# A change to a kernel

A Trainium2 kernel in Tile for eight cores. Each change is traced through the code before it is run; then its result is given, and at the end why.

## The inputs

From the reference program:

~~~python
kernel_name = 'mk_xattn_ffn_d1_seqx_r2_265ded'
~~~

The reference program's inputs, by name, type and shape, before any split over the cores:

~~~text
x: bfloat16 [2, 2048, 512]
ctx_768: bfloat16 [2, 77, 384]
L0_xattn_norm_g: bfloat16 [512]
L0_xattn_norm_b: bfloat16 [512]
L0_xattn_tnorm_g: bfloat16 [384]
L0_xattn_tnorm_b: bfloat16 [384]
L0_xattn_Wq: bfloat16 [512, 512]
L0_xattn_bq: bfloat16 [512]
L0_xattn_Wk: bfloat16 [384, 512]
L0_xattn_bk: bfloat16 [512]
L0_xattn_Wv: bfloat16 [384, 512]
L0_xattn_bv: bfloat16 [512]
L0_ffn_U1: bfloat16 [512, 128]
L0_ffn_V1: bfloat16 [128, 2048]
L0_ffn_b1: bfloat16 [2048]
L0_ffn_U2: bfloat16 [2048, 128]
L0_ffn_V2: bfloat16 [128, 512]
L0_ffn_b2: bfloat16 [512]
~~~

## The kernel

This version passes the check below.

~~~python
import ml_dtypes
import numpy as np
import concourse.bass as bass
from concourse import mybir
from concourse.libnrt import PhysicalAddress, get_dma_mask_from_physical, logical_to_physical_core_id
BF = mybir.dt.bfloat16
F32 = mybir.dt.float32
AX = mybir.AxisListType
ALU = mybir.AluOpType
AF = mybir.ActivationFunctionType
ENG = mybir.EngineType
H, HD, N, D, L = 16, 32, 77, 512, 384
EPS = 1e-5
PAIRS = 2
TOK = 256
def input_shard_spec():
    return {"x": ("core_a", ("core_b", "hbm"), None), "ctx_768": ("core_a", None, None)}
def _route(arm):
    rank = arm.logical % 8
    root = logical_to_physical_core_id((arm.logical - rank) % 128, arm.node_id_4 & 1, trn_type="TRN2")
    return rank, PhysicalAddress.from_phys(root), get_dma_mask_from_physical(arm.pa.phys % 128, root)
def _arrivals(arm):
    me = arm.pa.phys % 128
    n = 0
    for r in range(1, 8):
        src = logical_to_physical_core_id((arm.logical + r) % 128, arm.node_id_4 & 1, trn_type="TRN2")
        n += bin(get_dma_mask_from_physical(src, me)).count("1")
    return n
def _consts():
    sel = np.zeros((4, HD, 4, N), np.float32)
    for g in range(4):
        sel[:, g, g, :] = -1.0
    return np.eye(128, dtype=np.float32).astype(ml_dtypes.bfloat16), sel.reshape(128, 4 * N).astype(ml_dtypes.bfloat16)
def kernel(tc, ins, outs):
    nc = tc.nc
    out = outs[0]
    x = ins["x"]
    ctx = ins["ctx_768"]
    w = {k.replace("L0_xattn_", "").replace("L0_ffn_", "f_"): v for k, v in ins.items()}
    of = out.rearrange("b (c i p) d -> p (b c) i d", p=128, i=4)
    ident_c, sel_c = _consts()
    cst_d = nc.inline_tensor(ident_c, name="kconsts")
    sel_d = nc.inline_tensor(sel_c, name="kconsts2")
    with (
        tc.sbuf_pool(name="const", bufs=1) as cp,
        tc.sbuf_pool(name="work", bufs=2) as wp,
        tc.sbuf_pool(name="small", bufs=6) as sp,
        tc.psum_pool(name="psS", bufs=2) as ps_s,
        tc.psum_pool(name="psB", bufs=4) as ps_b,
        tc.psum_pool(name="psY", bufs=2) as ps_y,
    ):
        x_sb = [cp.tile([128, D], BF, name=f"x{i}") for i in range(4)]
        vec1 = cp.tile([22, 128], BF, name="vec1")
        vec2 = cp.tile([16, 128], BF, name="vec2")
        where = {"norm_g": (vec1, 0), "norm_b": (vec1, 4), "tnorm_g": (vec1, 8), "tnorm_b": (vec1, 11), "bq": (vec1, 14), "bk": (vec1, 18), "f_b1": (vec2, 0)}
        def load_vec(eng, nm):
            v, r = where[nm]
            n = w[nm].shape[0] // 128
            eng.dma_start(out=v[r:r + n, :], in_=w[nm].rearrange("(a b) -> a b", b=128))
        ctx_sb = cp.tile([N, L], BF, name="ctx")
        cst = cp.tile([128, 128], BF, name="cst")
        ident = cst[:]
        wk = cp.tile([128, 3, D], BF, name="wk")
        wq = cp.tile([128, 4, D], BF, name="wq")
        wv = cp.tile([128, 3, D], BF, name="wv")
        sel = cp.tile([128, 4, N], BF, name="sel")
        bv = cp.tile([1, D], BF, name="bv")
        u1 = cp.tile([128, 4, 128], BF, name="u1")
        v1 = cp.tile([128, 2048], BF, name="v1")
        u2 = cp.tile([128, 16, 128], BF, name="u2")
        v2 = cp.tile([128, D], BF, name="v2")
        b2 = cp.tile([128, D], BF, name="b2")
        zero = cp.tile([128, D], BF, name="zero")
        mhalf = cp.tile([128, 3], F32, name="mhalf")
        ones = cp.tile([1, 128], BF, name="ones")
        kT = cp.tile([128, 4, N], BF, name="kT")
        mx = [cp.tile([128, 128], BF, name=f"mx{i}") for i in range(4)]
        xnT = [cp.tile([128, 4, TOK], BF, name=f"xnT{j}") for j in range(PAIRS)]
        xh = [cp.tile([128, D], BF, name=f"xh{i}") for i in range(4)]
        qTs = [cp.tile([128, 4, TOK], BF, name=f"qT{j}") for j in range(PAIRS)]
        ch = cp.tile([N, L], BF, name="ch")
        va = cp.tile([N, H, HD + 1], BF, name="va")
        cT = cp.tile([128, 3, N], BF, name="cT")
        vcol1 = cp.tile([128, 22], F32, name="vcol1")
        vcol2 = cp.tile([128, 16], F32, name="vcol2")
        x1 = [cp.tile([128, D], BF, name=f"x1_{i}") for i in range(4)]
        xb = [cp.tile([128, D], F32, name=f"xb{i}") for i in range(4)]
        mT = [cp.tile([128, TOK], BF, name=f"mT{j}") for j in range(PAIRS)]
        eT = [cp.tile([N, H, TOK], BF, name=f"eT{j}") for j in range(PAIRS)]
        b1z = cp.tile([128, 2048], BF, name="b1z")
        onesq = cp.tile([128, 128], BF, name="onesq")
        u1c = cp.tile([128, 4, 128], BF, name="u1c")
        mean = cp.tile([128, 128], BF, name="mean")
        x1T = [cp.tile([128, 4, 128], BF, name=f"x1T{i}") for i in range(4)]
        pr = [cp.tile([128, 128], BF, name=f"pr{i}") for i in range(4)]
        pT = [cp.tile([128, 128], BF, name=f"pT{i}") for i in range(4)]
        gT = [cp.tile([128, 16, 128], BF, name=f"g{i}") for i in range(4)]
        qF = [cp.tile([128, 128], BF, name=f"qF{i}") for i in range(4)]
        obuf = [cp.tile([128, D], BF, name=f"o{i}") for i in range(4)]
        recv = [cp.tile([128, 8, D], BF, name=f"recv{i}") for i in range(4)]
        def col(nm, k):
            v, r = where[nm]
            return (vcol1 if v is vec1 else vcol2)[:, r + k:r + k + 1]
        def loads():
            sy, ac, po = nc.sync, nc.scalar, nc.gpsimd
            def xl(eng, i):
                eng.dma_start(out=x_sb[i][:], in_=x[0, i * 128:(i + 1) * 128, :])
            xl(sy, 0)
            ac.dma_start(out=ctx_sb[:], in_=ctx[0])
            xl(sy, 1)
            ac.dma_start(out=cst[:], in_=cst_d[:, :])
            load_vec(sy, "norm_g")
            load_vec(sy, "norm_b")
            load_vec(ac, "tnorm_g")
            load_vec(ac, "tnorm_b")
            load_vec(po, "bq")
            load_vec(po, "bk")
            po.dma_start(out=wk[:], in_=w["Wk"].rearrange("(k p) d -> p k d", p=128))
            sy.dma_start(out=wq[:], in_=w["Wq"].rearrange("(k p) d -> p k d", p=128))
            xl(sy, 2)
            xl(sy, 3)
            load_vec(sy, "f_b1")
            sy.dma_start(out=wv[:], in_=w["Wv"].rearrange("(k p) d -> p k d", p=128))
            sy.dma_start(out=bv[:], in_=w["bv"].rearrange("(o d) -> o d", o=1))
            sy.dma_start(out=sel[:].rearrange("p a n -> p (a n)"), in_=sel_d[:, :])
            sy.dma_start(out=u1[:], in_=w["f_U1"].rearrange("(k p) r -> p k r", p=128))
            sy.dma_start(out=v1[:], in_=w["f_V1"][:, :])
            sy.dma_start(out=b2[:], in_=w["f_b2"][:].partition_broadcast(128))
            sy.dma_start(out=u2[:], in_=w["f_U2"].rearrange("(k p) r -> p k r", p=128))
            sy.dma_start(out=v2[:], in_=w["f_V2"][:, :])
        def setup():
            nc.vector.memset(zero[:], 0.0)
            nc.vector.memset(mhalf[:], -0.5)
            nc.vector.memset(ones[:], 1.0)
            nc.vector.memset(mean[:], -1.0 / D)
            nc.vector.memset(va[:], 1.0)
            for i in range(4):
                nc.vector.memset(mx[i][:], 0.0)
        def gelu_table():
            nc.scalar.activation(dummy[:], mhalf[:, 0:1], AF.Gelu_apprx_tanh)
        dummy = cp.tile([128, 1], F32, name="dummy")
        def setup2():
            nc.scalar.activation(dummy[:], mhalf[:, 0:1], AF.Exp)
            busy(10)
        def busy(n):
            wu = ps_s.tile([128, D], F32, tag="s", name="wu")
            for r in range(n):
                nc.tensor.matmul(wu[:], lhsT=zero[:, 0:128], rhs=zero[:], start=True, stop=True)
        def ln_stats(srcs, p, ab):
            n = len(srcs)
            st = sp.tile([128, 3, 6], F32, tag="st", name="st")
            mv = sp.tile([128, 3, 2], F32, tag="mv", name="mv")
            ve = sp.tile([128, 3], F32, tag="ve", name="ve")
            rs = sp.tile([128, 3], F32, tag="rs", name="rs")
            for i, src in enumerate(srcs):
                nc.vector.bn_stats(out=st[:p[i], i, :], in_=src)
            for i in range(n):
                nc.vector.bn_aggr(out=mv[:p[i], i, :], in_=st[:p[i], i, :])
            nc.vector.tensor_scalar(ve[:p[0], 0:n], mv[:p[0], 0:n, 1], ab[0], ab[1], op0=ALU.mult, op1=ALU.add)
            nc.gpsimd.tensor_tensor(rs[:p[0], 0:n], ve[:p[0], 0:n], mhalf[:p[0], 0:n], op=ALU.pow)
            return [(mv[:p[i], i, 0:1], rs[:p[i], i:i + 1]) for i in range(n)]
        def ln_apply(dst, src, mr, eng=None):
            mu, rs = mr
            (eng or nc.vector).tensor_scalar(dst, src, mu, rs, op0=ALU.subtract, op1=ALU.mult)
        XAB = (1.0 + EPS, EPS * EPS)
        def vectors1():
            vps = ps_s.tile([128, 1024], BF, tag="s")
            nc.tensor.transpose(vps[:, 0:22], vec1[:], ident[0:22, 0:22])
            nc.vector.tensor_copy(vcol1[:], vps[:, 0:22])
        def vectors2():
            vps = ps_s.tile([128, 1024], BF, tag="s")
            nc.tensor.transpose(vps[:, 0:16], vec2[:], ident[0:16, 0:16])
            nc.scalar.copy(vcol2[:], vps[:, 0:16])
        def xT(j, act):
            for kk in range(2):
                ps = ps_y.tile([128, 4, TOK], BF, tag="y", name="xps")
                for t in range(2):
                    for k in range(2):
                        nc.tensor.transpose(ps[:, k, t * 128:(t + 1) * 128], xh[2 * j + t][:, (2 * kk + k) * 128:(2 * kk + k + 1) * 128], ident)
                for k in range(2 * kk, 2 * kk + 2):
                    if kk in act:
                        nc.scalar.activation(xnT[j][:, k, :], ps[:, k % 2, :], AF.Identity, bias=col("norm_b", k), scale=col("norm_g", k))
                    else:
                        nc.vector.tensor_scalar(xnT[j][:, k, :], ps[:, k % 2, :], col("norm_g", k), col("norm_b", k), op0=ALU.mult, op1=ALU.add)
        def q_proj(j, g, eng):
            if j == 0:
                ps = ps_b.tile([128, TOK], F32, tag="b", name="qps")
            else:
                ps = ps_y.tile([128, TOK], F32, tag="y", name="qps")
            for k in range(4):
                nc.tensor.matmul(ps[:], lhsT=wq[:, k, g * 128:(g + 1) * 128], rhs=xnT[j][:, k, :], start=(k == 0), stop=(k == 3))
            if eng is nc.scalar:
                nc.scalar.activation(qTs[j][:, g, :], ps[:], AF.Identity, bias=col("bq", g), scale=1.0)
            else:
                nc.vector.tensor_scalar(qTs[j][:, g, :], ps[:], col("bq", g), None, op0=ALU.add)
        def ctx_T():
            cps = ps_y.tile([128, 8, 128], BF, tag="y")
            for k in range(3):
                nc.tensor.transpose(cps[:, k, 0:N], ch[:, k * 128:(k + 1) * 128], ident[0:N, 0:N])
            for k in range(3):
                nc.vector.tensor_scalar(cT[:, k, :], cps[:, k, 0:N], col("tnorm_g", k), col("tnorm_b", k), op0=ALU.mult, op1=ALU.add)
        def k_proj():
            kps = ps_y.tile([128, 4, 128], F32, tag="y", name="kps")
            for g in range(4):
                for k in range(3):
                    nc.tensor.matmul(kps[:, g, 0:N], lhsT=wk[:, k, g * 128:(g + 1) * 128], rhs=cT[:, k, :], start=(k == 0), stop=(k == 2))
            nc.vector.tensor_tensor(kT[:], kps[:, :, 0:N], vcol1[:, 18:22].unsqueeze(2).broadcast_to([128, 4, N]), op=ALU.add)
        def v_proj():
            vp = ps_y.tile([128, D], F32, tag="y", name="vp")
            for k in range(3):
                nc.tensor.matmul(vp[0:N], lhsT=cT[:, k, :], rhs=wv[:, k, :], start=(k == 0), stop=False)
            nc.tensor.matmul(vp[0:N], lhsT=ones[:, 0:N], rhs=bv[:], start=False, stop=True)
            nc.vector.tensor_copy(va[:, :, 0:HD], vp[0:N].rearrange("p (h d) -> p h d", d=HD))
        def s_max(j, t, rg, warm=True):
            r = slice(HD * rg, HD * rg + HD)
            ps = ps_s.tile([128, 4, N], F32, tag="s", name="sps")
            if warm:
                nc.tensor.matmul(ps[:].rearrange("p g n -> p (g n)"), lhsT=zero[:, 0:128], rhs=zero[:, 0:4 * N], start=True, stop=True)
            for g in range(4):
                nc.tensor.matmul(ps[:, g, :], lhsT=qTs[j][r, g, t * 128:(t + 1) * 128], rhs=kT[r, g, :], start=True, stop=True)
            nc.vector.reduce_max(out=mx[2 * j + t][:, HD * rg:HD * rg + 4], in_=ps[:], axis=AX.X)
        def max_T(j):
            mp = ps_s.tile([128, 1024], BF, tag="s", name="mp")
            for t in range(2):
                nc.tensor.transpose(mp[:, t * 128:(t + 1) * 128], mx[2 * j + t][:], ident)
            nc.vector.tensor_copy(mT[j][:], mp[:, 0:TOK])
        def scores_exp(j, hf, rp):
            rgs = (2 * rp, 2 * rp + 1)
            ps = [ps_b.tile([128, 2, TOK], F32, tag="b", name="stps") for _ in rgs]
            for gi in range(2):
                g = 2 * hf + gi
                for q, rg in enumerate(rgs):
                    r = slice(HD * rg, HD * rg + HD)
                    nc.tensor.matmul(ps[q][0:N, gi, :], lhsT=kT[r, g, :], rhs=qTs[j][r, g, :], start=True, stop=False)
                for q, rg in enumerate(rgs):
                    r = slice(HD * rg, HD * rg + HD)
                    nc.tensor.matmul(ps[q][0:N, gi, :], lhsT=sel[r, g, :], rhs=mT[j][r, :], start=False, stop=True)
            ev = eT[j][:].rearrange("p (g r) t -> p g r t", r=4)
            for q, rg in enumerate(rgs):
                nc.scalar.activation(ev[:, 2 * hf:2 * hf + 2, rg, :], ps[q][0:N], AF.Exp, scale=float(1.0 / np.sqrt(HD)))
        yps = {}
        def pv(i):
            j, t = i // 2, i % 2
            pool, tg = (ps_s, "s") if i == 3 else (ps_y, "y")
            yps[i] = [pool.tile([128, 8, HD + 1], F32, tag=tg, name=f"yp{hf}") for hf in range(2)]
            for h in range(H):
                nc.tensor.matmul(yps[i][h // 8][:, h % 8, :], lhsT=eT[j][:, h, t * 128:(t + 1) * 128], rhs=va[:, h, :], start=True, stop=True)
        def recip(i):
            ri = sp.tile([128, H], F32, tag="ri", name="ri")
            for hf in range(2):
                nc.vector.reciprocal(out=ri[:, 8 * hf:8 * hf + 8].unsqueeze(2), in_=yps[i][hf][:, :, HD:HD + 1])
            return ri, wp.tile([128, H, HD], BF, tag="ys", name="ys")
        def scale(i, hf, ry):
            ri, ys = ry
            nc.vector.tensor_tensor(ys[:, 8 * hf:8 * hf + 8, :], yps[i][hf][:, :, 0:HD], ri[:, 8 * hf:8 * hf + 8].unsqueeze(2).broadcast_to([128, 8, HD]), op=ALU.mult)
        def resid(i, ry):
            nc.vector.tensor_tensor(x1[i][:], ry[1][:].rearrange("p h d -> p (h d)"), x_sb[i][:], op=ALU.add)
        def residual_bias(i):
            nc.gpsimd.tensor_tensor(xb[i][:], x1[i][:], b2[:], op=ALU.add)
        class Stats:
            def __init__(self, src):
                self.src = src
                self.st = sp.tile([128, 6], F32, tag="st1", name="st1")
                self.mv = sp.tile([128, 2], F32, tag="mv1", name="mv1")
                self.ve = sp.tile([128, 1], F32, tag="ve1", name="ve1")
                self.rs = sp.tile([128, 1], F32, tag="rs1", name="rs1")
            def bn(self):
                nc.vector.bn_stats(out=self.st[:], in_=self.src)
            def aggr(self):
                nc.vector.bn_aggr(out=self.mv[:], in_=self.st[:])
            def rstd(self):
                nc.vector.tensor_scalar(self.ve[:], self.mv[:, 1:2], 1.0, EPS, op0=ALU.mult, op1=ALU.add)
                nc.gpsimd.tensor_tensor(self.rs[:], self.ve[:], mhalf[:, 0:1], op=ALU.pow)
        hps = {}
        def center_u1():
            ps = ps_s.tile([128, 128], F32, tag="s", name="cps1")
            for k in range(4):
                nc.tensor.matmul(ps[:], lhsT=mean[:], rhs=u1[:, k, :], start=(k == 0), stop=(k == 3))
            nc.vector.tensor_tensor(u1c[:], u1[:], ps[:].unsqueeze(1).broadcast_to([128, 4, 128]), op=ALU.add)
        def x1_T(i, eng):
            pool, tg = (ps_s, "s") if i < 2 else (ps_b, "b")
            ps = pool.tile([128, 8, 128], BF, tag=tg, name="hps")
            for k in range(4):
                nc.tensor.transpose(ps[:, k, :], x1[i][:, k * 128:(k + 1) * 128], ident)
            if eng is nc.scalar:
                nc.scalar.copy(x1T[i][:], ps[:, 0:4, :])
            else:
                nc.vector.tensor_copy(x1T[i][:], ps[:, 0:4, :])
        def p_mm(i, st):
            pool, tg = (ps_s, "s") if i < 2 else (ps_b, "b")
            ps = pool.tile([128, 128], F32, tag=tg, name="pps")
            for k in range(4):
                nc.tensor.matmul(ps[:], lhsT=x1T[i][:, k, :], rhs=u1c[:, k, :], start=(k == 0), stop=(k == 3))
            nc.vector.tensor_scalar(pr[i][:], ps[:], st.rs[:], None, op0=ALU.mult)
        qps = {}
        def p_T(i):
            pool, tg = (ps_s, "s") if i < 2 else (ps_b, "b")
            ps = pool.tile([128, 1024], BF, tag=tg, name="pTp")
            nc.tensor.transpose(ps[:, 0:128], pr[i][:], ident)
            nc.vector.tensor_copy(pT[i][:], ps[:, 0:128])
        def v1_gelu(i, q, fold):
            hp = ps_b.tile([128, 4, 128], F32, tag="b", name="hp")
            for f in range(4 * q, 4 * q + 4):
                nc.tensor.matmul(hp[:, f % 4, :], lhsT=v1[:, f * 128:(f + 1) * 128], rhs=pT[i][:], start=True, stop=not fold)
                if fold:
                    nc.tensor.matmul(hp[:, f % 4, :], lhsT=b1z[:, f * 128:(f + 1) * 128], rhs=onesq[:], start=False, stop=True)
            if fold:
                nc.scalar.activation(gT[i][:, 4 * q:4 * q + 4, :], hp[:], AF.Gelu_apprx_tanh)
            else:
                for f in range(4 * q, 4 * q + 4):
                    nc.scalar.activation(gT[i][:, f, :], hp[:, f % 4, :], AF.Gelu_apprx_tanh, bias=col("f_b1", f), scale=1.0)
        def u2_mm(i, q):
            if q == 0:
                qps[i] = ps_y.tile([128, 128], F32, tag="y", name="qp")
            for f in range(4 * q, 4 * q + 4):
                nc.tensor.matmul(qps[i][:], lhsT=u2[:, f, :], rhs=gT[i][:, f, :], start=(f == 0), stop=(f == 15))
        def q_copy(i):
            nc.vector.tensor_copy(qF[i][:], qps[i][:])
        def v2_out(i):
            op = ps_s.tile([128, D], F32, tag="s", name="op")
            nc.tensor.matmul(op[:], lhsT=qF[i][:], rhs=v2[:], start=True, stop=True)
            nc.vector.tensor_tensor(obuf[i][:], op[:], xb[i][:], op=ALU.add)
        with tc.collective(replica_groups=[list(range(8))], shared_outs=[r[:] for r in recv], sems=4) as cc:
            def send(i):
                for arm in tc.SwitchCoreId([ENG.Pool, ENG.SP], n=256):
                    rank, pa, mask = _route(arm)
                    if rank != 0:
                        cc.remote_dma(recv[i][:, rank, :], obuf[i][:], remote_sem=cc.sems[i], pid=pa.pnc, routing_id=pa.rid, dma_engine_mask=mask)
                    else:
                        if i == 0:
                            cc.wait_entry_barrier(synchronizes=[r[:] for r in recv])
                        cc.wait_inc(cc.sems[i], _arrivals(arm), acquire=[recv[i][:]])
                        nc.sync.dma_start(out=of[:, 0, i], in_=obuf[i][:])
                        nc.sync.dma_start(out=of[:, 1:8, i], in_=recv[i][:, 1:8])
            with tc.manual_schedule(engines={ENG.PE, ENG.Activation, ENG.DVE, ENG.Pool, ENG.SP}):
                setup()
                loads()
                setup2()
                n = ln_stats([x_sb[0][:], x_sb[1][:]], (128, 128), XAB)
                nk = ln_stats([ctx_sb[:]], (N,), (1.0, EPS))
                ln_apply(xh[0][:], x_sb[0][:], n[0])
                ln_apply(xh[1][:], x_sb[1][:], n[1])
                vectors1()
                ln_apply(ch[:], ctx_sb[:], nk[0])
                busy(2)
                xT(0, (0,))
                ctx_T()
                busy(3)
                q_proj(0, 0, nc.scalar)
                q_proj(0, 1, nc.scalar)
                n = ln_stats([x_sb[2][:], x_sb[3][:]], (128, 128), XAB)
                nc.gpsimd.memset(onesq[:], 1.0)
                nc.gpsimd.memset(b1z[:], 0.0)
                nc.gpsimd.dma_start(out=b1z[0:1, :], in_=w["f_b1"].rearrange("(o d) -> o d", o=1))
                k_proj()
                q_proj(0, 2, nc.scalar)
                q_proj(0, 3, nc.scalar)
                ln_apply(xh[2][:], x_sb[2][:], n[0])
                ln_apply(xh[3][:], x_sb[3][:], n[1])
                s_max(0, 0, 0)
                s_max(0, 0, 1)
                xT(1, (0, 1))
                s_max(0, 0, 2)
                s_max(0, 0, 3)
                for rg in range(4):
                    s_max(0, 1, rg)
                q_proj(1, 0, nc.scalar)
                q_proj(1, 1, nc.scalar)
                max_T(0)
                q_proj(1, 2, nc.scalar)
                q_proj(1, 3, nc.vector)
                scores_exp(0, 0, 0)
                scores_exp(0, 0, 1)
                s_max(1, 0, 0)
                s_max(1, 0, 1)
                v_proj()
                scores_exp(0, 1, 0)
                s_max(1, 0, 2)
                s_max(1, 0, 3)
                scores_exp(0, 1, 1)
                center_u1()
                for rg in range(4):
                    s_max(1, 1, rg)
                pv(0)
                max_T(1)
                ra = recip(0)
                scale(0, 0, ra)
                scale(0, 1, ra)
                scores_exp(1, 0, 0)
                pv(1)
                scores_exp(1, 0, 1)
                rb = recip(1)
                resid(0, ra)
                sa = Stats(x1[0][:])
                scale(1, 0, rb)
                sa.bn()
                scale(1, 1, rb)
                sa.aggr()
                resid(1, rb)
                sa.rstd()
                x1_T(0, nc.vector)
                scores_exp(1, 1, 0)
                sb = Stats(x1[1][:])
                sb.bn()
                sb.aggr()
                sb.rstd()
                scores_exp(1, 1, 1)
                gelu_table()
                p_mm(0, sa)
                x1_T(1, nc.vector)
                p_T(0)
                p_mm(1, sb)
                vectors2()
                pv(2)
                F = (True, True, False, False)
                v1_gelu(0, 0, F[0])
                p_T(1)
                pv(3)
                v1_gelu(0, 1, F[1])
                residual_bias(0)
                rc = recip(2)
                scale(2, 0, rc)
                scale(2, 1, rc)
                resid(2, rc)
                sc = Stats(x1[2][:])
                sc.bn()
                rd = recip(3)
                sc.aggr()
                scale(3, 0, rd)
                sc.rstd()
                scale(3, 1, rd)
                residual_bias(1)
                seq = [(i, q) for i in range(4) for q in range(4)]
                for n, (i, q) in enumerate(seq):
                    u2_mm(i, q)
                    if q == 3:
                        q_copy(i)
                    if n + 2 < 16:
                        v1_gelu(*seq[n + 2], F[seq[n + 2][1]])
                    if q == 0 and i > 0:
                        v2_out(i - 1)
                        send(i - 1)
                    if n == 0:
                        x1_T(2, nc.vector)
                        resid(3, rd)
                        sd = Stats(x1[3][:])
                        sd.bn()
                        sd.aggr()
                        sd.rstd()
                        residual_bias(2)
                        residual_bias(3)
                    if n == 2:
                        p_mm(2, sc)
                    if n == 3:
                        x1_T(3, nc.vector)
                    if n == 4:
                        p_T(2)
                    if n == 6:
                        p_mm(3, sd)
                    if n == 8:
                        p_T(3)
                v2_out(3)
                send(3)
~~~

## The check

Each version is built for the chip and then run in the instruction-level simulator with its race detector on. The run must end, and the outputs must be finite and agree with the reference within bounds. A version can fail by a data race, a semaphore race, a deadlock, NaN or inf, wrong values, a read of memory that it has not written, or a refusal by the build. The simulator fills memory that was never written with NaN and refuses most reads of bytes that still belong to an earlier tile. Tile gives a tile its slot at its first write; tiles of one tag take their slots in the order in which the code first writes them, while other ready work may be reordered; a deadlock over slots is found when the kernel is built.

## Change 1, to the kernel above

~~~diff
--- before.py
+++ after.py
@@ -50,9 +50,9 @@
         tc.psum_pool(name="psY", bufs=2) as ps_y,
     ):
         x_sb = [cp.tile([128, D], BF, name=f"x{i}") for i in range(4)]
-        vec1 = cp.tile([22, 128], BF, name="vec1")
-        vec2 = cp.tile([16, 128], BF, name="vec2")
-        where = {"norm_g": (vec1, 0), "norm_b": (vec1, 4), "tnorm_g": (vec1, 8), "tnorm_b": (vec1, 11), "bq": (vec1, 14), "bk": (vec1, 18), "f_b1": (vec2, 0)}
+        vec1 = cp.tile([18, 128], BF, name="vec1")
+        vec2 = cp.tile([20, 128], BF, name="vec2")
+        where = {"norm_g": (vec1, 0), "norm_b": (vec1, 4), "tnorm_g": (vec1, 8), "tnorm_b": (vec1, 11), "bq": (vec1, 14), "bk": (vec2, 16), "f_b1": (vec2, 0)}
         def load_vec(eng, nm):
             v, r = where[nm]
             n = w[nm].shape[0] // 128
@@ -72,6 +72,7 @@
         b2 = cp.tile([128, D], BF, name="b2")
         zero = cp.tile([128, D], BF, name="zero")
         mhalf = cp.tile([128, 3], F32, name="mhalf")
+        mone = cp.tile([128, 1], F32, name="mone")
         ones = cp.tile([1, 128], BF, name="ones")
         kT = cp.tile([128, 4, N], BF, name="kT")
         mx = [cp.tile([128, 128], BF, name=f"mx{i}") for i in range(4)]
@@ -81,8 +82,8 @@
         ch = cp.tile([N, L], BF, name="ch")
         va = cp.tile([N, H, HD + 1], BF, name="va")
         cT = cp.tile([128, 3, N], BF, name="cT")
-        vcol1 = cp.tile([128, 22], F32, name="vcol1")
-        vcol2 = cp.tile([128, 16], F32, name="vcol2")
+        vcol1 = cp.tile([128, 18], F32, name="vcol1")
+        vcol2 = cp.tile([128, 20], F32, name="vcol2")
         x1 = [cp.tile([128, D], BF, name=f"x1_{i}") for i in range(4)]
         xb = [cp.tile([128, D], F32, name=f"xb{i}") for i in range(4)]
         mT = [cp.tile([128, TOK], BF, name=f"mT{j}") for j in range(PAIRS)]
@@ -114,12 +115,12 @@
             load_vec(ac, "tnorm_g")
             load_vec(ac, "tnorm_b")
             load_vec(po, "bq")
-            load_vec(po, "bk")
             po.dma_start(out=wk[:], in_=w["Wk"].rearrange("(k p) d -> p k d", p=128))
             sy.dma_start(out=wq[:], in_=w["Wq"].rearrange("(k p) d -> p k d", p=128))
+            load_vec(sy, "bk")
+            load_vec(sy, "f_b1")
             xl(sy, 2)
             xl(sy, 3)
-            load_vec(sy, "f_b1")
             sy.dma_start(out=wv[:], in_=w["Wv"].rearrange("(k p) d -> p k d", p=128))
             sy.dma_start(out=bv[:], in_=w["bv"].rearrange("(o d) -> o d", o=1))
             sy.dma_start(out=sel[:].rearrange("p a n -> p (a n)"), in_=sel_d[:, :])
@@ -132,6 +133,7 @@
             nc.vector.memset(zero[:], 0.0)
             nc.vector.memset(mhalf[:], -0.5)
             nc.vector.memset(ones[:], 1.0)
+            nc.vector.memset(mone[:], -1.0)
             nc.vector.memset(mean[:], -1.0 / D)
             nc.vector.memset(va[:], 1.0)
             for i in range(4):
@@ -142,8 +144,8 @@
         def setup2():
             nc.scalar.activation(dummy[:], mhalf[:, 0:1], AF.Exp)
             busy(10)
-        def busy(n):
-            wu = ps_s.tile([128, D], F32, tag="s", name="wu")
+        def busy(n, late=False):
+            wu = ps_b.tile([128, D], F32, tag="b", name="wu") if late else ps_s.tile([128, D], F32, tag="s", name="wu")
             for r in range(n):
                 nc.tensor.matmul(wu[:], lhsT=zero[:, 0:128], rhs=zero[:], start=True, stop=True)
         def ln_stats(srcs, p, ab):
@@ -162,15 +164,21 @@
         def ln_apply(dst, src, mr, eng=None):
             mu, rs = mr
             (eng or nc.vector).tensor_scalar(dst, src, mu, rs, op0=ALU.subtract, op1=ALU.mult)
+        def ln_apply_act(dst, src, mr):
+            mu, rs = mr
+            nb = sp.tile([128, 1], F32, tag="nb", name="nb")
+            nc.gpsimd.tensor_tensor(nb[:], mu, rs, op=ALU.mult)
+            nc.gpsimd.tensor_tensor(nb[:], nb[:], mone[:], op=ALU.mult)
+            nc.scalar.activation(dst, src, AF.Identity, bias=nb[:], scale=rs)
         XAB = (1.0 + EPS, EPS * EPS)
         def vectors1():
             vps = ps_s.tile([128, 1024], BF, tag="s")
-            nc.tensor.transpose(vps[:, 0:22], vec1[:], ident[0:22, 0:22])
-            nc.vector.tensor_copy(vcol1[:], vps[:, 0:22])
+            nc.tensor.transpose(vps[:, 0:18], vec1[:], ident[0:18, 0:18])
+            nc.vector.tensor_copy(vcol1[:], vps[:, 0:18])
         def vectors2():
             vps = ps_s.tile([128, 1024], BF, tag="s")
-            nc.tensor.transpose(vps[:, 0:16], vec2[:], ident[0:16, 0:16])
-            nc.scalar.copy(vcol2[:], vps[:, 0:16])
+            nc.tensor.transpose(vps[:, 0:20], vec2[:], ident[0:20, 0:20])
+            nc.vector.tensor_copy(vcol2[:], vps[:, 0:20])
         def xT(j, act):
             for kk in range(2):
                 ps = ps_y.tile([128, 4, TOK], BF, tag="y", name="xps")
@@ -183,7 +191,7 @@
                     else:
                         nc.vector.tensor_scalar(xnT[j][:, k, :], ps[:, k % 2, :], col("norm_g", k), col("norm_b", k), op0=ALU.mult, op1=ALU.add)
         def q_proj(j, g, eng):
-            if j == 0:
+            if j == 0 or g >= 2:
                 ps = ps_b.tile([128, TOK], F32, tag="b", name="qps")
             else:
                 ps = ps_y.tile([128, TOK], F32, tag="y", name="qps")
@@ -194,28 +202,26 @@
             else:
                 nc.vector.tensor_scalar(qTs[j][:, g, :], ps[:], col("bq", g), None, op0=ALU.add)
         def ctx_T():
-            cps = ps_y.tile([128, 8, 128], BF, tag="y")
+            cps = ps_s.tile([128, 8, 128], BF, tag="s")
             for k in range(3):
                 nc.tensor.transpose(cps[:, k, 0:N], ch[:, k * 128:(k + 1) * 128], ident[0:N, 0:N])
             for k in range(3):
                 nc.vector.tensor_scalar(cT[:, k, :], cps[:, k, 0:N], col("tnorm_g", k), col("tnorm_b", k), op0=ALU.mult, op1=ALU.add)
         def k_proj():
-            kps = ps_y.tile([128, 4, 128], F32, tag="y", name="kps")
+            kps = ps_s.tile([128, 4, 128], F32, tag="s", name="kps")
             for g in range(4):
                 for k in range(3):
                     nc.tensor.matmul(kps[:, g, 0:N], lhsT=wk[:, k, g * 128:(g + 1) * 128], rhs=cT[:, k, :], start=(k == 0), stop=(k == 2))
-            nc.vector.tensor_tensor(kT[:], kps[:, :, 0:N], vcol1[:, 18:22].unsqueeze(2).broadcast_to([128, 4, N]), op=ALU.add)
+            nc.vector.tensor_tensor(kT[:], kps[:, :, 0:N], vcol2[:, 16:20].unsqueeze(2).broadcast_to([128, 4, N]), op=ALU.add)
         def v_proj():
-            vp = ps_y.tile([128, D], F32, tag="y", name="vp")
+            vp = ps_b.tile([128, D], F32, tag="b", name="vp")
             for k in range(3):
                 nc.tensor.matmul(vp[0:N], lhsT=cT[:, k, :], rhs=wv[:, k, :], start=(k == 0), stop=False)
             nc.tensor.matmul(vp[0:N], lhsT=ones[:, 0:N], rhs=bv[:], start=False, stop=True)
             nc.vector.tensor_copy(va[:, :, 0:HD], vp[0:N].rearrange("p (h d) -> p h d", d=HD))
-        def s_max(j, t, rg, warm=True):
+        def s_max(j, t, rg):
             r = slice(HD * rg, HD * rg + HD)
             ps = ps_s.tile([128, 4, N], F32, tag="s", name="sps")
-            if warm:
-                nc.tensor.matmul(ps[:].rearrange("p g n -> p (g n)"), lhsT=zero[:, 0:128], rhs=zero[:, 0:4 * N], start=True, stop=True)
             for g in range(4):
                 nc.tensor.matmul(ps[:, g, :], lhsT=qTs[j][r, g, t * 128:(t + 1) * 128], rhs=kT[r, g, :], start=True, stop=True)
             nc.vector.reduce_max(out=mx[2 * j + t][:, HD * rg:HD * rg + 4], in_=ps[:], axis=AX.X)
@@ -241,7 +247,7 @@
         yps = {}
         def pv(i):
             j, t = i // 2, i % 2
-            pool, tg = (ps_s, "s") if i == 3 else (ps_y, "y")
+            pool, tg = (ps_s, "s") if i % 2 else (ps_y, "y")
             yps[i] = [pool.tile([128, 8, HD + 1], F32, tag=tg, name=f"yp{hf}") for hf in range(2)]
             for h in range(H):
                 nc.tensor.matmul(yps[i][h // 8][:, h % 8, :], lhsT=eT[j][:, h, t * 128:(t + 1) * 128], rhs=va[:, h, :], start=True, stop=True)
@@ -278,7 +284,7 @@
                 nc.tensor.matmul(ps[:], lhsT=mean[:], rhs=u1[:, k, :], start=(k == 0), stop=(k == 3))
             nc.vector.tensor_tensor(u1c[:], u1[:], ps[:].unsqueeze(1).broadcast_to([128, 4, 128]), op=ALU.add)
         def x1_T(i, eng):
-            pool, tg = (ps_s, "s") if i < 2 else (ps_b, "b")
+            pool, tg = (ps_y, "y") if i < 2 else (ps_b, "b")
             ps = pool.tile([128, 8, 128], BF, tag=tg, name="hps")
             for k in range(4):
                 nc.tensor.transpose(ps[:, k, :], x1[i][:, k * 128:(k + 1) * 128], ident)
@@ -349,38 +355,45 @@
                 q_proj(0, 0, nc.scalar)
                 q_proj(0, 1, nc.scalar)
                 n = ln_stats([x_sb[2][:], x_sb[3][:]], (128, 128), XAB)
+                vectors2()
+                k_proj()
+                q_proj(0, 2, nc.scalar)
+                q_proj(0, 3, nc.scalar)
+                ln_apply_act(xh[2][:], x_sb[2][:], n[0])
+                ln_apply_act(xh[3][:], x_sb[3][:], n[1])
                 nc.gpsimd.memset(onesq[:], 1.0)
                 nc.gpsimd.memset(b1z[:], 0.0)
                 nc.gpsimd.dma_start(out=b1z[0:1, :], in_=w["f_b1"].rearrange("(o d) -> o d", o=1))
-                k_proj()
-                q_proj(0, 2, nc.scalar)
-                q_proj(0, 3, nc.scalar)
-                ln_apply(xh[2][:], x_sb[2][:], n[0])
-                ln_apply(xh[3][:], x_sb[3][:], n[1])
                 s_max(0, 0, 0)
                 s_max(0, 0, 1)
-                xT(1, (0, 1))
+                busy(1, True)
                 s_max(0, 0, 2)
                 s_max(0, 0, 3)
-                for rg in range(4):
-                    s_max(0, 1, rg)
+                xT(1, (0, 1))
+                s_max(0, 1, 0)
+                v_proj()
+                s_max(0, 1, 1)
+                s_max(0, 1, 2)
+                busy(1, True)
+                s_max(0, 1, 3)
                 q_proj(1, 0, nc.scalar)
+                max_T(0)
                 q_proj(1, 1, nc.scalar)
-                max_T(0)
-                q_proj(1, 2, nc.scalar)
+                q_proj(1, 2, nc.vector)
                 q_proj(1, 3, nc.vector)
                 scores_exp(0, 0, 0)
                 scores_exp(0, 0, 1)
+                center_u1()
                 s_max(1, 0, 0)
                 s_max(1, 0, 1)
-                v_proj()
+                s_max(1, 0, 2)
                 scores_exp(0, 1, 0)
-                s_max(1, 0, 2)
                 s_max(1, 0, 3)
+                s_max(1, 1, 0)
                 scores_exp(0, 1, 1)
-                center_u1()
-                for rg in range(4):
-                    s_max(1, 1, rg)
+                s_max(1, 1, 1)
+                s_max(1, 1, 2)
+                s_max(1, 1, 3)
                 pv(0)
                 max_T(1)
                 ra = recip(0)
@@ -392,35 +405,34 @@
                 rb = recip(1)
                 resid(0, ra)
                 sa = Stats(x1[0][:])
+                sa.bn()
                 scale(1, 0, rb)
-                sa.bn()
+                sa.aggr()
                 scale(1, 1, rb)
-                sa.aggr()
-                resid(1, rb)
                 sa.rstd()
                 x1_T(0, nc.vector)
                 scores_exp(1, 1, 0)
+                resid(1, rb)
                 sb = Stats(x1[1][:])
                 sb.bn()
                 sb.aggr()
                 sb.rstd()
+                p_mm(0, sa)
                 scores_exp(1, 1, 1)
                 gelu_table()
-                p_mm(0, sa)
                 x1_T(1, nc.vector)
                 p_T(0)
                 p_mm(1, sb)
-                vectors2()
                 pv(2)
                 F = (True, True, False, False)
                 v1_gelu(0, 0, F[0])
-                p_T(1)
                 pv(3)
                 v1_gelu(0, 1, F[1])
                 residual_bias(0)
                 rc = recip(2)
                 scale(2, 0, rc)
                 scale(2, 1, rc)
+                p_T(1)
                 resid(2, rc)
                 sc = Stats(x1[2][:])
                 sc.bn()
~~~

### Trace

1. Hunks in order.
 - `vec1` goes 22→18 rows and `vec2` 16→20; `bk` moves to `vec2` rows 16-19.
 - New `mone` [128,1] F32; `vcol1` becomes 18 wide, `vcol2` 20 wide.
 - `loads`: `bk` goes from the Pool queue to SP, and `f_b1` loads earlier.
 - `setup`: memset of `mone`.
 - `busy(n, late)`: tag "b" when late.
 - New `ln_apply_act` on Pool and ScalarE, tag "nb".
 - `vectors1`/`vectors2` resized; the `vectors2` copy moves to VectorE.
 - `q_proj` with j=1, g>=2 takes tag "b".
 - `ctx_T` and `k_proj` go from "y" to "s"; `v_proj` goes from "y" to "b".
 - `s_max` loses its zero matmul.
 - `pv(1)` goes from "y" to "s"; `x1_T(0)` and `x1_T(1)` go from "s" to "y".
 - Main order: `vectors2`, `v_proj`, `xT(1)`, `center_u1` and `p_mm(0)` move; `p_T(1)` moves from before `pv(3)` to after `scale(2, 1, rc)`.

2. Vector packing. `vec1` holds norm_g 0-3, norm_b 4-7, tnorm_g 8-10, tnorm_b 11-13 and bq 14-17, which is 18 rows. `vec2` holds f_b1 0-15 (2048/128 = 16) and bk 16-19, which is 20 rows. Is `vcol2` written before `k_proj` reads `vcol2[:, 16:20]`? `vectors2()` is now written directly before `k_proj()`, and both `load_vec(sy, "bk")` and `load_vec(sy, "f_b1")` come before it. `col("f_b1", f)` reads columns 8-15 later. All rows are filled and the transposes use matching `ident` sizes.

3. `ln_apply_act`. `nb` = mu·rs, then times `mone` = -1.0, so Identity(rs·x - mu·rs) equals (x-mu)·rs. `mone` is memset in `setup()` on all 128 partitions. The Pool operands `mu`, `rs` and `nb` are SBUF, so the no-PSUM rule for GpSimd is respected. ScalarE takes per-partition bias and scale pointers, which the Trainium skill's ScalarE page allows. `nb` has six slots and two uses. Values agree.

4. `s_max` without the warm matmul. Were the columns relied on as zeros? `reduce_max` reads `ps[:]` of [128,4,77], and the four matmuls with start=True cover g=0..3 fully. Nothing accumulates across them, so one start clearing the bits of the bank loses no partial sum. The removed matmul carried no needed data.

5. Bank sizes. "s" has 2 slots, "b" 4 and "y" 2, eight banks in all. `kps` is 4·128·4 = 2048 bytes; `cps` is 8·128·2 = 2048; `vp` is 2048; `yp` is 8·33·4 = 1056. Each fits one bank.

6. Tag "y" in the new order: `xT(0)` takes two tiles, `xT(1)` two, `q_proj(1,0)` and `q_proj(1,1)` one each, `pv(0)` two, `x1_T(0)`, `x1_T(1)`, `pv(2)` two, then `qp`. `x1_T(0)` needs a slot of `pv(0)`, whose last readers `scale(0, 0, ra)` and `scale(0, 1, ra)` are written earlier. `pv(2)` follows both `x1_T` copies, and the first `qp` follows `scale(2, ...)`. Each release lies before its need.

7. Tag "b": `q_proj(0, ...)`, the late `busy`, `v_proj`, `q_proj(1,2)`, `q_proj(1,3)`, then `scores_exp` pairs and `hp`. Every tile is drained within its own function, or is never read (`wu`). No call of this tag holds a tile across another call.

8. Tag "s" up to `pv(1)`: `wu`, `vps`, `cps`, `kps`, `sps`, `mp` and `cps1` are each drained in their own function. `pv(1)` then takes both slots. The next user is `p_mm(0, sa)`, written after `scale(1, 0, rb)` and `scale(1, 1, rb)`. Is `p_mm(0)` able to wait on a later DVE instruction? No, since both scales precede its `tensor_scalar`.

9. Tag "s" afterwards: `p_mm(0)`, `p_T(0)`, `p_mm(1)`, then `pv(3)`, where `pool, tg = (ps_s, "s") if i % 2 else (ps_y, "y")` gives two "s" tiles: both slots. The next "s" tile in written order is that of `p_T(1)`. The diff left its pool line alone: `pool, tg = (ps_s, "s") if i < 2 else (ps_b, "b")`, so i=1 gives "s".

10. When is a slot of `pv(3)` released? Its tiles are read by `rd = recip(3)`, `scale(3, 0, rd)` and `scale(3, 1, rd)`, all on VectorE. In the new text VectorE runs: recip(2), scale(2,0), scale(2,1), the `p_T(1)` copy `nc.vector.tensor_copy(pT[i][:], ps[:, 0:128])`, resid(2), bn_stats, recip(3), bn_aggr, scale(3,0), and so on. So the readers that free the slots stand after the `p_T(1)` copy.

11. The cycle. The PE transpose of `p_T(1)` needs a free "s" slot, hence scale(3,0) or scale(3,1). Those stand behind the `p_T(1)` copy on VectorE. The copy needs the transpose. Before the change `p_T(1)` stood before `pv(3)`, when its slot came from the drained `p_T(0)` or `p_mm(1)`, so no such loop existed.

12. Could the scheduler lift recip(3) and scale(3) above the copy? The block is `tc.manual_schedule(engines={ENG.PE, ENG.Activation, ENG.DVE, ENG.Pool, ENG.SP})`, which names DVE and PE. As printed, that fixes the written order on both, and VectorE's queue is strict FIFO. Could the transpose take its slot before `pv(3)`? First writes of one tag keep the code's order, and the pv(3) matmuls are written first on PE. Neither escape is open on the printed lines; the inner handling of `manual_schedule` is not printed.

13. Remaining places. `p_mm(0)` before `scores_exp(1, 1, 1)` needs `sa.rs` and `x1T[0]`, both produced earlier. `center_u1` still precedes `p_mm(0)`. `v_proj` fills `va` before `pv(0)`, after the `va` memset. `b1z` and `onesq` on Pool still precede `v1_gelu`. No value fault appears.

14. Weighing: the values, shapes and other slot chains hold. One fault stands: `p_T(1)` asks for a third "s" bank while `pv(3)` holds both, with their release queued behind its own copy on VectorE. It is certain if the manual order is kept. The forecast is a slot deadlock, found when the kernel is built.

Verdict before the run: it deadlocks (chance of passing: 6 in 100).

### Result

The version deadlocked.

~~~text
concourse.bass_interp.DeadlockException: Deadlock detected!
Tile pTp_772 (needed by I-773, InstMatmult from kernel.py::305) is waiting for a slot of tag 's' of pool 'psS' (bufs=2); all of that tag's slots are held by yp0_737, yp1_738.
If the tiles on a line above must be live at the same time, raise bufs= for their tag or give some of them another tag.
Core 0, ins I-774, InstTensorCopy from kernel.py::306 deadlocked waiting for instruction I-773, InstMatmult from kernel.py::305 to complete in instruction I-774
Core 0, ins I-775, InstTensorTensor from kernel.py::263 deadlocked waiting for instruction I-774, InstTensorCopy from kernel.py::306 to start in instruction I-775
Core 0, ins I-780, InstBNStats from kernel.py::274 deadlocked waiting for instruction I-775, InstTensorTensor from kernel.py::263 to complete in instruction I-780
Core 0, ins I-782, InstReciprocal from kernel.py::257 deadlocked waiting for instruction I-780, InstBNStats from kernel.py::274 to start in instruction I-782
Core 0, ins I-783, InstReciprocal from kernel.py::257 deadlocked waiting for instruction I-782, InstReciprocal from kernel.py::257 to start in instruction I-783
Core 0, ins I-785, InstBNStatsAggregate from kernel.py::276 deadlocked waiting for instruction I-780, InstBNStats from kernel.py::274 to complete in instruction I-785
Core 0, ins I-785, InstBNStatsAggregate from kernel.py::276 deadlocked waiting for instruction I-783, InstReciprocal from kernel.py::257 to start in instruction I-785
Core 0, ins I-786, InstTensorTensor from kernel.py::261 deadlocked waiting for instruction I-782, InstReciprocal from kernel.py::257 to complete in instruction I-786
Core 0, ins I-786, InstTensorTensor from kernel.py::261 deadlocked waiting for instruction I-785, InstBNStatsAggregate from kernel.py::276 to start in instruction I-786
Core 0, ins I-787, InstTensorScalarPtr from kernel.py::278 deadlocked waiti
~~~

## Trying a fix

Steps 9 to 11 found it: pTp_772 is the tile of p_T(1), I-773 its transpose, I-774 its copy, and yp0_737 and yp1_738 are pv(3)'s. Giving p_T(1) tag "b" supplies a slot freed ahead of it and keeps the new order. The message is cut at I-787.

~~~diff
--- before.py
+++ after.py
@@ -301,5 +301,5 @@
         qps = {}
         def p_T(i):
-            pool, tg = (ps_s, "s") if i < 2 else (ps_b, "b")
+            pool, tg = (ps_s, "s") if i < 1 else (ps_b, "b")
             ps = pool.tile([128, 1024], BF, tag=tg, name="pTp")
             nc.tensor.transpose(ps[:, 0:128], pr[i][:], ident)
~~~

Tag "b" has four slots. Before the tile of p_T(1) come the hp tiles of v1_gelu(0, 0) and v1_gelu(0, 1), and before those the stps tiles, drained by exponentials that wait on nothing later. The tile stays 2048 bytes and the bank count stays eight. Its copy precedes resid(2) on VectorE, so the next hp and hps tiles find slots. A numeric or race fault hidden by the build's stop remains possible, but none is visible. Chance of passing: 88 in 100.

The patched version passed the check.

The pass confirms that this wait over slots was the obstacle and that no second fault stood behind it in the check. The patch cures the fault by giving the tile a slot that does not depend on `pv(3)`. It adds no order between instructions written in the code and keeps the moved `p_T(1)`; in return that tile shares the four "b" slots with the `hp` tiles. The patched version was not run on a chip.

## Why change 1 failed

The deciding rule is in the message: a tile waits until a slot of its tag is free. With the written order kept on VectorE under `tc.manual_schedule`, a reader that frees the slot must not stand behind the waiting tile's own copy. In the passing kernel `pv(3)` also took both "s" slots, but `p_T(1)` was written before it, which protected these lines.

On a chip. The build stops while the instructions are being ordered, so no program exists and nothing reaches a chip.

The trace in hindsight. Steps 9 to 11 decided it, and the runs bear them out.

Two side statements are false. Step 11 says "its slot came from the drained `p_T(0)` or `p_mm(1)`"; in the passing kernel the two "s" tiles written just before that of `p_T(1)` were those of `p_mm(1)` and `vectors2()`, so `p_T(0)` is wrongly named. Step 8 says "each drained in their own function"; `wu` has no reader. Step 7's list of "b" users is also incomplete: it leaves out the tiles of `x1_T`, `p_mm` and `p_T` for i = 2 and 3, which are drained in their own functions too, so its conclusion stands.

Step 12 left the handling of `manual_schedule` open; the printed chain, in code order on VectorE, settles that for this build. The patched version passed, which agrees with steps 2 to 7 and 13, where no other fault was found.

To carry over. When a tile's first write is moved past another allocation of the same tag, count the slots live at the new place. If all are held, check that the last uses of at least one holder can finish without waiting for the moved tile, either through data or through the order of instructions on any engine. Under a manual schedule the written order on each engine that it orders counts as such a wait.
